# A change to a kernel

A Trainium2 kernel in raw Bass. Each change is traced through the code before it is run; then its result is given, and at the end why.

## The inputs

From the reference program:

~~~python
kernel_name = 'mk_macaron_d1_jaxref_r8_023bc1'
_drawn_inputs = setup_inputs
def setup_inputs(seed: int=0):
    np.random.seed(seed)
    _w = jnp.asarray
    def _L0_attn_setup():
        import jax, jax.numpy as jnp
        import numpy as np
        KEY_DIM = 16
        key = jax.random.key(seed)
        k1, k2, k3, k4, k5 = jax.random.split(key, 5)
        B, N, D, H, KD, VD = (2, 256, 128, 16, 16, 64)
        return {'x': jax.random.normal(k1, (B, N, D), dtype=jnp.float32), 'query_proj': jax.random.normal(k2, (H, KD, D), dtype=jnp.float32) * 0.02, 'key_proj': jax.random.normal(k3, (H, KD, D), dtype=jnp.float32) * 0.02, 'value_proj': jax.random.normal(k4, (H, VD, D), dtype=jnp.float32) * 0.02, 'output_proj': jax.random.normal(k5, (D, H, VD), dtype=jnp.float32) * 0.02}
    _L0_attn_in = _L0_attn_setup()
    def _L0_ffn_setup():
        import jax, jax.numpy as jnp
        import numpy as np
        NS, L, H = (8, 256, 128)
        M, E, K = (512, 8, 2)
        EPS = 1e-09
        key = jax.random.key(seed)
        ks = jax.random.split(key, 5)
        s = 0.02
        return {'x': jax.random.normal(ks[0], (NS, L, H), jnp.float32), 'Wr': jax.random.normal(ks[1], (H, E), jnp.float32) * s, 'br': jnp.zeros((E,), jnp.float32), 'W1': jax.random.normal(ks[2], (E, H, M), jnp.float32) * s, 'b1': jnp.zeros((E, M), jnp.float32), 'W2': jax.random.normal(ks[3], (E, M, H), jnp.float32) * s, 'b2': jnp.zeros((E, H), jnp.float32)}
    _L0_ffn_in = _L0_ffn_setup()
    _d = {'L0_attn_x': _L0_attn_in['x'], 'L0_attn_query_proj': _L0_attn_in['query_proj'], 'L0_attn_key_proj': _L0_attn_in['key_proj'], 'L0_attn_value_proj': _L0_attn_in['value_proj'], 'L0_attn_output_proj': _L0_attn_in['output_proj'], 'L0_ffn_Wr': _L0_ffn_in['Wr'], 'L0_ffn_br': _L0_ffn_in['br'], 'L0_ffn_W1': _L0_ffn_in['W1'], 'L0_ffn_b1': _L0_ffn_in['b1'], 'L0_ffn_W2': _L0_ffn_in['W2'], 'L0_ffn_b2': _L0_ffn_in['b2']}
    _x0 = _d['L0_attn_x']
    _d['L0_attn_x'] = jax.random.normal(jax.random.fold_in(jax.random.key(seed), 1), (2, 1024, 128), dtype=_x0.dtype)
    del _x0
    return _d
def setup_inputs(seed=0):
    import zlib
    import numpy as np
    out = dict(_drawn_inputs(seed))
    spreads = {'L0_ffn_br': (0.0, 0.1), 'L0_ffn_b1': (0.0, 0.469), 'L0_ffn_b2': (0.0, 0.1)}
    factors = {'L0_attn_query_proj': 8.0,
     'L0_attn_key_proj': 8.0,
     'L0_attn_value_proj': 8.0,
     'L0_attn_output_proj': 8.0}
    for name, (base, spread) in spreads.items():
        noise = np.random.default_rng([zlib.crc32(name.encode()), seed]).standard_normal(out[name].shape)
        drawn = base * np.exp(spread * noise) if base else spread * noise
        out[name] = jnp.asarray(drawn.astype(out[name].dtype))
    for name, factor in factors.items():
        out[name] = (out[name] * factor).astype(out[name].dtype)
    return out
~~~

## The kernel

This version passes the check below.

~~~python
import concourse.bass as bass
from concourse import mybir
from contextlib import ExitStack
F32 = mybir.dt.float32
F32R = mybir.dt.float32r
ALU = mybir.AluOpType
ACT = mybir.ActivationFunctionType
AX = mybir.AxisListType
P = 128
D = 128
B, N = 2, 1024
TOK = B * N
NT = TOK // P
GR = TOK // 512
TPG = NT // GR
E, M = 8, 512
MC = M // P
H, KD, VD = 16, 16, 64
MT = N // P
NP = H // 2
PAIRS = B * NP
STEPS = PAIRS * MT
ERING, VRING, SLOTS = 8, 4, 3
LEAD = 5
LN_EPS = 1e-5
EPS = 1e-9
SCALE = float(KD) ** -0.5
C_ID, C_PRI = 0, P
C_W = P + E
def macaron_kernel(nc, x, cst, wqk, wv, wo, wr, br, w1, b1, w2, b2, out):
    ctx = ExitStack()
    with ctx:
        def sem(name):
            return ctx.enter_context(nc.semaphore(name))
        def sb(name, shape, dt, stack=ctx):
            return stack.enter_context(nc.sbuf_tensor(name, shape, dt))
        ps = ctx.enter_context(nc.psum_tensor("ps", [P, 8 * 512], F32))
        def bank(b, n=1):
            return ps[:, b * 512:(b + n) * 512]
        xt = sb("xt", [P, NT, D], F32)
        xhi = sb("xhi", [P, TOK], F32R)
        xlo = sb("xlo", [P, TOK], F32R)
        xn = sb("xn", [P, 2, TPG, D], F32)
        consts = sb("consts", [P, C_W], F32)
        ident = consts[:, C_ID:C_ID + P]
        priority = consts[:, C_PRI:C_PRI + E]
        stats = sb("stats", [P, NT, 6], F32)
        mv = sb("mv", [P, NT, 2], F32)
        rstd = sb("rstd", [P, NT], F32)
        mark = sb("mark", [P, 8], F32)
        mhalf = sb("mhalf", [P, TPG], F32)
        wr_sb = sb("wr_sb", [P, E], F32)
        br_sb = sb("br_sb", [P, E], F32)
        b1_sb = sb("b1_sb", [P, 2, MC], F32)
        b2_sb = sb("b2_sb", [P, E], F32)
        w1raw = sb("w1raw", [P, 2, M], F32)
        w2raw = sb("w2raw", [P, 2, MC * D], F32)
        w1hi = sb("w1hi", [P, 2, M], F32R)
        w1lo = sb("w1lo", [P, 2, M], F32R)
        w2hi = sb("w2hi", [P, 2, MC * D], F32R)
        w2lo = sb("w2lo", [P, 2, MC * D], F32R)
        ffn = ExitStack()
        gb = sb("gb", [P, 2, TOK], F32, ffn)
        hf = sb("hf", [P, MC, 512], F32, ffn)
        hhi = sb("hhi", [P, 2, MC, 512], F32R, ffn)
        xf = sb("xf", [P, TOK], F32, ffn)
        hlo = sb("hlo", [P, 2, MC, 512], F32R, ffn)
        ysc = sb("ysc", [P, 2, 512], F32, ffn)
        pr = sb("pr", [P, NT, E], F32, ffn)
        gw = sb("gw", [P, NT, E], F32, ffn)
        pick = sb("pick", [P, 2, NT, E], F32, ffn)
        rest = sb("rest", [P, NT, E], F32, ffn)
        rcol = sb("rcol", [P, NT], F32, ffn)
        col = sb("col", [P, NT], F32, ffn)
        gte = sb("gte", [P, E, NT], F32, ffn)
        gT = sb("gT", [P, P], F32, ffn)
        acc = sb("acc", [P, TOK], F32, ffn)
        ffn.close()
        att = ExitStack()
        oT1 = ExitStack()
        oT_b1 = sb("oT_b1", [P, NP, N], F32, oT1)
        oT1.close()
        V = sb("V", [P, NT, H * VD], F32, att)
        oT_b0 = sb("oT_b0", [P, NP, N], F32, att)
        oT = (oT_b0, oT_b1)
        qs = sb("qs", [P, 2, N], F32R, att)
        ks = sb("ks", [P, 2, N], F32R, att)
        wo_sb = sb("wo_sb", [P, NP, D], F32, att)
        vs = sb("vs", [P, VRING, 2 * VD], F32, att)
        nmax = sb("nmax", [P, ERING], F32, att)
        esum = sb("esum", [P, ERING], F32, att)
        rsum = sb("rsum", [P, 2 * VRING], F32, att)
        early = ExitStack()
        sthi = sb("sthi", [P, 4, 512], F32R, early)
        stlo = sb("stlo", [P, 4, 512], F32R, early)
        wqkraw = sb("wqkraw", [P, 4 * P], F32, early)
        wqkhi = sb("wqkhi", [P, 4 * P], F32R, early)
        wqklo = sb("wqklo", [P, 4 * P], F32R, early)
        wvraw = sb("wvraw", [P, H * VD], F32, early)
        wvhi = sb("wvhi", [P, H * VD], F32R, early)
        wvlo = sb("wvlo", [P, H * VD], F32R, early)
        early.close()
        ef = sb("ef", [P, ERING, N], F32, att)
        att.close()
        qkd = nc.dram_tensor("qk_parts", [2, H, 2, KD, TOK], F32, kind="Internal").ap()
        gd = [nc.dram_tensor(f"gates{f}", [P, P], F32, kind="Internal").ap() for f in range(2)]
        x_v = x.rearrange("b n d -> (b n) d").rearrange("(g t p) d -> g p t d", g=GR, p=P)
        out_v = out.rearrange("b n d -> (b n) d").rearrange("(g t p) d -> g p t d", g=GR, p=P)
        s_x = [sem(f"s_x{g}") for g in range(GR)]
        s_cst = sem("s_cst")
        s_fill = sem("s_fill")
        s_out = sem("s_out")
        class Norm:
            def __init__(self, k, src):
                self.k, self.src = k, src
                self.back = sem(f"n{k}_back")
                self.res = sem(f"n{k}_res")
                self.st = sem(f"n{k}_st")
                self.mv = sem(f"n{k}_mv")
                self.eps = sem(f"n{k}_eps")
                self.rstd = sem(f"n{k}_rstd")
                self.xn = sem(f"n{k}_xn")
                self.fwd = sem(f"n{k}_fwd")
                self.x32 = sem(f"n{k}_x32")
                self.hi = sem(f"n{k}_hi")
                self.lo = sem(f"n{k}_lo")
        norms = [Norm(0, None), Norm(1, acc), Norm(2, None), Norm(3, acc)]
        def back_bank(n, g):
            return g if n.k == 2 else (4, 5, 0, 1)[g]
        def back_pe(pe, n, g):
            for t in range(TPG):
                at = (g * TPG + t) * P
                last = nc.tensor.transpose(bank(back_bank(n, g))[:, t * P:(t + 1) * P], n.src[:, at:at + P], ident)
            last.then_inc(n.back, 1)
        def residual_dve(dve, n, g):
            dve.wait_ge(n.back, g - 1 if n.k == 2 else g + 1)
            xg = xt[:, g * TPG:(g + 1) * TPG, :]
            nc.vector.tensor_tensor(xg, xg, bank(back_bank(n, g)).rearrange("p (t d) -> p t d", d=D),
                                    ALU.add).then_inc(n.res, 1)
        def forward_pe(pe, n, g):
            pe.wait_ge(n.xn, g + 1)
            if g >= 2:
                pe.wait_ge(n.lo, g - 1)
            for t in range(TPG):
                last = nc.tensor.transpose(bank(6 + g % 2)[:, t * P:(t + 1) * P], xn[:, g % 2, t, :], ident)
            last.then_inc(n.fwd, 1)
        def norm_pe(pe, n, F):
            for g in range(GR + 1):
                if g < GR:
                    forward_pe(pe, n, g)
                if g > 0:
                    logits_pe(pe, F, g - 1)
        def high_act(act, n, g):
            cols = slice(g * 512, (g + 1) * 512)
            act.wait_ge(n.fwd, g + 1)
            if n.k != 1:
                nc.scalar.activation(xf[:, cols], bank(6 + g % 2), ACT.Copy).then_inc(n.x32, 1)
            nc.scalar.activation(xhi[:, cols], bank(6 + g % 2), ACT.Copy).then_inc(n.hi, 1)
        def norm_act(act, n):
            for g in range(GR):
                high_act(act, n, g)
        def norm_pool(pool, n):
            for g in range(GR):
                r = rstd[:, g * TPG:(g + 1) * TPG]
                pool.wait_ge(n.mv, g + 1)
                nc.gpsimd.tensor_scalar(r, mv[:, g * TPG:(g + 1) * TPG, 1], LN_EPS, None, ALU.add).then_inc(n.eps, 1)
                pool.wait_ge(n.eps, g + 1)
                nc.gpsimd.tensor_tensor(r, r, mhalf[:, :], ALU.pow).then_inc(n.rstd, 1)
        def statistics_dve(dve, n, g):
            if n.k == 0:
                dve.wait_ge(s_x[g], 16)
            elif n.k == 2 and g < 2:
                dve.wait_ge(s_res, TPG * (g + 1))
            else:
                residual_dve(dve, n, g)
                dve.wait_ge(n.res, g - 1 if n.k == 2 else g + 1)
            for t in range(g * TPG, (g + 1) * TPG):
                last = nc.vector.bn_stats(stats[:, t, :], xt[:, t, :])
            last.then_inc(n.st, 1)
            dve.wait_ge(n.st, g + 1)
            for t in range(g * TPG, (g + 1) * TPG):
                last = nc.vector.bn_aggr(mv[:, t, :], stats[:, t, :])
            last.then_inc(n.mv, 1)
        def scaled_dve(dve, n, g):
            dve.wait_ge(n.rstd, g + 1)
            if g >= 2:
                dve.wait_ge(n.fwd, g - 1)
            for t in range(TPG):
                a = g * TPG + t
                last = nc.vector.tensor_scalar(xn[:, g % 2, t, :], xt[:, a, :], mv[:, a, 0:1], rstd[:, a:a + 1],
                                               ALU.subtract, ALU.mult)
            last.then_inc(n.xn, 1)
        def low_dve(dve, n, g):
            cols = slice(g * 512, (g + 1) * 512)
            dve.wait_ge(n.hi, g + 1)
            nc.vector.tensor_tensor(xlo[:, cols], bank(6 + g % 2), xhi[:, cols].bitcast(F32),
                                    ALU.subtract).then_inc(n.lo, 1)
        def norm_dve(dve, n):
            done = 2 if n.k == 2 else 0
            for g in range(done, GR + 2):
                if g < GR:
                    statistics_dve(dve, n, g)
                if done <= g - 1 < GR:
                    scaled_dve(dve, n, g - 1)
                if g >= 2:
                    low_dve(dve, n, g - 2)
        class Ffn:
            def __init__(self, f, n, after):
                self.f, self.n, self.after = f, n, after
                self.logit = sem(f"f{f}_logit")
                self.sh = sem(f"f{f}_sh")
                self.ex = sem(f"f{f}_ex")
                self.lg = sem(f"f{f}_lg")
                self.chain = sem(f"f{f}_chain")
                self.g = sem(f"f{f}_g")
                self.gT = sem(f"f{f}_gT")
                self.gTs = sem(f"f{f}_gTs")
                self.gd = sem(f"f{f}_gd")
                self.acc0 = sem(f"f{f}_acc0")
                self.whi = sem(f"f{f}_whi")
                self.wready = sem(f"f{f}_wready")
                self.h = sem(f"f{f}_h")
                self.gelu = sem(f"f{f}_gelu")
                self.hi = sem(f"f{f}_hi")
                self.lo = sem(f"f{f}_lo")
                self.y = sem(f"f{f}_y")
                self.scaled = sem(f"f{f}_scaled")
                self.acc = sem(f"f{f}_acc")
                self.w = [sem(f"f{f}_w{u}") for u in range(2)]
                self.gb = [sem(f"f{f}_gb{u}") for u in range(2)]
                self.b1 = [sem(f"f{f}_b1{u}") for u in range(2)]
        ffns = [Ffn(0, norms[0], norms[1]), Ffn(1, norms[2], norms[3])]
        Y0 = A0 = 2
        S0 = L0 = 4
        SKEW = 3
        def load_expert(q, F, e, u):
            q.dma_start(w1raw[:, u, :], w1[bass.ds(e, 1), :, :].rearrange("a p n -> (a p) n")).then_inc(F.w[u], 16)
            q.dma_start(w2raw[:, u, :], w2[bass.ds(e, 1), :, :].rearrange("a p n -> (a p) n")).then_inc(F.w[u], 16)
        def load_gates(q, F, e, u):
            src = gd[F.f].rearrange("a b -> (a b)").rearrange("(e n) -> e n", e=E)[bass.ds(e, 1), :]
            q.dma_start(gb[:, u, :], src.broadcast_to([P, TOK])).then_inc(F.gb[u], 16)
        def load_bias(q, F, e, u):
            q.dma_start(b1_sb[:, u, :], b1[bass.ds(e, 1), :, :].rearrange("a p n -> (a p) n")).then_inc(F.b1[u], 16)
        def first_weights_sync(sp, F):
            for e in range(2):
                load_expert(sp, F, e, e)
                load_bias(sp, F, e, e)
        def first_weights_act(act, F):
            act.wait_ge(F.w[0], 32)
            high_weights(F, 0)
        def first_weights_pool(pool, F):
            pool.wait_ge(F.whi, 1)
            low_weights(F, 0)
        def high_weights(F, u):
            nc.scalar.activation(w1hi[:, u, :], w1raw[:, u, :], ACT.Copy)
            nc.scalar.activation(w2hi[:, u, :], w2raw[:, u, :], ACT.Copy).then_inc(F.whi, 1)
        def low_weights(F, u):
            nc.gpsimd.tensor_tensor(w1lo[:, u, :], w1raw[:, u, :], w1hi[:, u, :].bitcast(F32), ALU.subtract)
            nc.gpsimd.tensor_tensor(w2lo[:, u, :], w2raw[:, u, :], w2hi[:, u, :].bitcast(F32),
                                    ALU.subtract).then_inc(F.wready, 1)
        def ffn_sync(sp, F):
            sp.wait_ge(F.gTs, 1)
            sp.dma_start(gd[F.f], gT[:, :]).then_inc(F.gd, 16)
            sp.wait_ge(F.gd, 16)
            for e in range(2):
                load_gates(sp, F, e, e)
            with sp.Fori(0, E // 2 - 1) as i:
                for u in range(2):
                    sp.wait_ge(F.wready, i * 2 + (u + 1))
                    load_expert(sp, F, i * 2 + (u + 2), u)
                for u in range(2):
                    sp.wait_ge(F.gelu, i * 32 + 16 * (u + 1))
                    load_bias(sp, F, i * 2 + (u + 2), u)
                    sp.wait_ge(F.scaled, i * 8 + (S0 + 4 * (u + 1)))
                    load_gates(sp, F, i * 2 + (u + 2), u)
        def ffn_units(eng, body):
            body(0, True, False)
            with eng.Fori(1, E // 2 - 1) as i:
                body(i, False, False)
            body(E // 2 - 1, False, True)
        def next_expert(i, s):
            return s % GR == 0 and not (isinstance(i, int) and i == E // 2 - 1 and s >= GR)
        def logits_pe(pe, F, g):
            pe.wait_ge(F.n.x32, g + 1)
            for t in range(g * TPG, (g + 1) * TPG):
                last = nc.tensor.matmul(bank(5)[:, t * E:(t + 1) * E], xf[:, t * P:(t + 1) * P], wr_sb[:, :],
                                        start=True, stop=True)
            last.then_inc(F.logit, 1)
        def ffn_pe(pe, F):
            pe.wait_ge(F.n.lo, GR)
            def hidden(i, s, mc):
                u, tt = (s // GR) % 2, s % GR
                if tt == 0 and mc == 0:
                    pe.wait_ge(F.wready, i * 2 + (s // GR + 1))
                if not (isinstance(i, int) and i == 0 and s == 0):
                    pe.wait_ge(F.gelu, i * 32 + (4 * s + mc - 3))
                w = slice(mc * P, (mc + 1) * P)
                cols = slice(tt * 512, (tt + 1) * 512)
                nc.tensor.matmul(bank(mc), w1lo[:, u, w], xhi[:, cols], start=True, stop=False)
                nc.tensor.matmul(bank(mc), w1hi[:, u, w], xlo[:, cols], start=False, stop=False)
                nc.tensor.matmul(bank(mc), w1hi[:, u, w], xhi[:, cols], start=False, stop=True).then_inc(F.h, 1)
            def output(i, s, mc):
                u, tt = s // GR, s % GR
                if mc == 0:
                    pe.wait_ge(F.scaled, i * 8 + (s + S0 - 3))
                pe.wait_ge(F.lo, i * 32 + (4 * s + mc + 1 + L0))
                w = slice(mc * D, (mc + 1) * D)
                y = bank(4 + s % 4)
                nc.tensor.matmul(y, w2lo[:, u, w], hhi[:, s % 2, mc, :], start=(mc == 0), stop=False)
                nc.tensor.matmul(y, w2hi[:, u, w], hlo[:, s % 2, mc, :], start=False, stop=False)
                last = nc.tensor.matmul(y, w2hi[:, u, w], hhi[:, s % 2, mc, :], start=False, stop=(mc == MC - 1))
                if mc == MC - 1:
                    last.then_inc(F.y, 1)
            for mc in range(MC):
                hidden(0, 0, mc)
            def body(i, first, last):
                for s in range(2 * GR):
                    if first and s == 2:
                        pe.wait_ge(F.g, 1)
                        nc.tensor.transpose(bank(7)[:, 0:P], gte[:, :, :].rearrange("p e t -> p (e t)"),
                                            ident).then_inc(F.gT, 1)
                    for mc in range(MC):
                        if not (last and s == 2 * GR - 1):
                            hidden(i, s + 1, mc)
                        if first and s == 3 and mc == 0:
                            pe.wait_ge(F.gTs, 1)
                        output(i, s, mc)
            ffn_units(pe, body)
            pe.wait_ge(F.gelu, GR * E * MC)
            for g in range(GR):
                pe.wait_ge(F.acc, A0 + GR * (E - 1) + g + 1)
                back_pe(pe, F.after, g)
        def ffn_act(act, F):
            act.wait_ge(F.sh, 1)
            nc.scalar.activation(pr[:, :, :], pr[:, :, :], ACT.Exp).then_inc(F.ex, 1)
            def front(i, s):
                u = s // GR % 2
                if s % GR == 0:
                    act.wait_ge(F.b1[u], i * 16 + (s // (2 * GR) + 1) * 16)
                for mc in range(MC):
                    act.wait_ge(F.h, i * 32 + (4 * s + mc + 1))
                    act.wait_ge(F.lo, i * 32 + (4 * s + mc + 1))
                    nc.scalar.activation(hf[:, mc, :], bank(mc), ACT.Gelu,
                                         bias=b1_sb[:, u, mc:mc + 1]).then_inc(F.gelu, 1)
            def back(i, s):
                if next_expert(i, s):
                    u = (s // GR + 1) % 2
                    e = i * 2 + s // GR
                    act.wait_ge(F.y, e * 4 + Y0)
                    act.wait_ge(F.w[u], (i + (s // GR + 1) // 2) * 32 + 32)
                    high_weights(F, u)
            def body(i, first, last):
                for s in range(2 * GR):
                    if not (last and s == 2 * GR - 1):
                        front(i, s + 1)
                    back(i, s)
            front(0, 0)
            ffn_units(act, body)
        def ffn_pool(pool, F):
            nc.gpsimd.memset(acc[:, :], 0.0).then_inc(F.acc0, 1)
            if F.f == 0:
                first_weights_pool(pool, F)
                att_weights_pool(pool)
            def body(i, first, last):
                for s in range(2 * GR):
                    tt = s % GR
                    pool.wait_ge(F.scaled, i * 8 + (s + 1 + S0))
                    a = acc[:, tt * 512:(tt + 1) * 512]
                    nc.gpsimd.tensor_tensor(a, a, ysc[:, s % 2, :], ALU.add).then_inc(F.acc, 1)
                    if tt == GR - 2 and not last:
                        pool.wait_ge(F.whi, i * 2 + (s // GR + 3))
                        low_weights(F, s // GR)
            pool.wait_ge(F.whi, 2)
            low_weights(F, 1)
            pool.wait_ge(F.acc0, 1)
            ffn_units(pool, body)
        def ffn_dve(dve, F):
            dve.wait_ge(F.logit, GR)
            nc.vector.tensor_tensor(pr[:, :, :], bank(5)[:, 0:NT * E].rearrange("p (t e) -> p t e", e=E),
                                    br_sb[:, :].unsqueeze(1).broadcast_to([P, NT, E]), ALU.add).then_inc(F.lg, 1)
            dve.wait_ge(F.lg, 1)
            nc.vector.tensor_reduce(col[:, :], pr[:, :, :], AX.X, ALU.max).then_inc(F.lg, 1)
            dve.wait_ge(F.lg, 2)
            nc.vector.tensor_tensor(pr[:, :, :], pr[:, :, :], col[:, :].unsqueeze(2).broadcast_to([P, NT, E]),
                                    ALU.subtract).then_inc(F.sh, 1)
            nc.vector.memset(mark[:, 0 + 4 * F.f:1 + 4 * F.f], 0.0).then_inc(F.scaled, S0)
            nc.vector.memset(mark[:, 1 + 4 * F.f:2 + 4 * F.f], 0.0).then_inc(F.acc, A0)
            nc.vector.memset(mark[:, 2 + 4 * F.f:3 + 4 * F.f], 0.0).then_inc(F.y, Y0)
            nc.vector.memset(mark[:, 3 + 4 * F.f:4 + 4 * F.f], 0.0).then_inc(F.lo, L0)
            def router():
                count = [0]
                def link(ins):
                    count[0] += 1
                    ins.then_inc(F.chain, 1)
                def linked():
                    dve.wait_ge(F.chain, count[0])
                def over(t):
                    return t.unsqueeze(2).broadcast_to([P, NT, E])
                dve.wait_ge(F.ex, 1)
                link(nc.vector.tensor_reduce(col[:, :], pr[:, :, :], AX.X, ALU.add))
                yield
                linked()
                link(nc.vector.reciprocal(rcol[:, :], col[:, :]))
                yield
                linked()
                link(nc.vector.tensor_tensor(pr[:, :, :], pr[:, :, :], over(rcol[:, :]), ALU.mult))
                for k in range(2):
                    src = (pr, rest)[k]
                    one = pick[:, k, :, :]
                    yield
                    linked()
                    link(nc.vector.tensor_reduce(col[:, :], src[:, :, :], AX.X, ALU.max))
                    yield
                    linked()
                    link(nc.vector.tensor_tensor(one, src[:, :, :], over(col[:, :]), ALU.is_equal))
                    yield
                    linked()
                    link(nc.vector.tensor_tensor(gw[:, :, :], one, priority.unsqueeze(1).broadcast_to([P, NT, E]),
                                                 ALU.mult))
                    yield
                    linked()
                    link(nc.vector.tensor_reduce(col[:, :], gw[:, :, :], AX.X, ALU.max))
                    yield
                    linked()
                    link(nc.vector.tensor_tensor(one, gw[:, :, :], over(col[:, :]), ALU.is_equal))
                    if k == 0:
                        yield
                        linked()
                        link(nc.vector.scalar_tensor_tensor(rest[:, :, :], one, -2.0, pr[:, :, :], ALU.mult, ALU.add))
                yield
                linked()
                link(nc.vector.tensor_tensor(gw[:, :, :], pick[:, 0, :, :], pick[:, 1, :, :], ALU.add))
                yield
                linked()
                link(nc.vector.tensor_tensor(gw[:, :, :], gw[:, :, :], pr[:, :, :], ALU.mult))
                for last in range(2):
                    yield
                    linked()
                    link(nc.vector.tensor_reduce(col[:, :], gw[:, :, :], AX.X, ALU.add))
                    yield
                    linked()
                    link(nc.vector.tensor_scalar(col[:, :], col[:, :], EPS, None, ALU.add))
                    yield
                    linked()
                    link(nc.vector.reciprocal(rcol[:, :], col[:, :]))
                    yield
                    linked()
                    if not last:
                        link(nc.vector.tensor_tensor(gw[:, :, :], gw[:, :, :], over(rcol[:, :]), ALU.mult))
                nc.vector.scalar_tensor_tensor(gte[:, :, :].rearrange("p e t -> p t e"), gw[:, :, :], 0.5,
                                               over(rcol[:, :]), ALU.mult, ALU.mult).then_inc(F.g, 1)
            def front(i, s, gates=iter(())):
                dve.wait_ge(F.y, i * 8 + (s + Y0 - 1))
                for mc in range(MC):
                    dve.wait_ge(F.gelu, i * 32 + (4 * s + mc + 1))
                    nc.vector.tensor_copy(hhi[:, s % 2, mc, :], hf[:, mc, :]).then_inc(F.hi, 1)
                    next(gates, None)
                    dve.wait_ge(F.hi, i * 32 + (4 * s + mc + 1))
                    nc.vector.tensor_tensor(hlo[:, s % 2, mc, :], hf[:, mc, :], hhi[:, s % 2, mc, :].bitcast(F32),
                                            ALU.subtract).then_inc(F.lo, 1)
                    next(gates, None)
            def back(i, s):
                u, tt = s // GR, s % GR
                if tt == 0:
                    dve.wait_ge(F.gb[u], i * 16 + 16)
                dve.wait_ge(F.y, i * 8 + (s + 1 + Y0))
                dve.wait_ge(F.acc, i * 8 + (s + A0 - 1))
                nc.vector.scalar_tensor_tensor(ysc[:, s % 2, :], bank(4 + s % 4), b2_sb[:, bass.ds(i * 2 + u, 1)],
                                               gb[:, u, tt * 512:(tt + 1) * 512], ALU.add,
                                               ALU.mult).then_inc(F.scaled, 1)
            def body(i, first, last):
                for s in range(2 * GR):
                    if not (last and s + SKEW >= 2 * GR):
                        front(i, s + SKEW)
                    back(i, s)
            gates = router()
            for _ in range(3):
                next(gates)
            for s in range(SKEW):
                front(0, s, gates)
            for _ in gates:
                pass
            dve.wait_ge(F.gT, 1)
            nc.vector.tensor_copy(gT[:, :], bank(7)[:, 0:P]).then_inc(F.gTs, 1)
            ffn_units(dve, body)
        s_wv = sem("s_wv")
        s_wqk = sem("s_wqk")
        s_whi = sem("s_whi")
        s_wlo = sem("s_wlo")
        s_qk = sem("s_qk")
        s_qkhi = sem("s_qkhi")
        s_qklo = sem("s_qklo")
        s_st = [sem(f"s_st{u}") for u in range(4)]
        s_v = sem("s_v")
        s_va = sem("s_va")
        s_wo = sem("s_wo")
        s_pair = [sem(f"s_pair{u}") for u in range(2)]
        s_s = sem("s_s")
        s_max = sem("s_max")
        s_exp = sem("s_exp")
        s_rs = sem("s_rs")
        s_vs = sem("s_vs")
        s_av = [sem(f"s_av{half}") for half in range(2)]
        s_o = [sem(f"s_o{half}") for half in range(2)]
        s_op = sem("s_op")
        s_res = sem("s_res")
        V_BANKS = (4, 5, 0, 1)
        UNITS = [(what, hg, g) for g in range(GR) for what in range(2) for hg in range(2)]
        PAIR_DMAS = 6
        HEADS = 2 * STEPS
        def slot_bank(u):
            return 2 * (u % SLOTS)
        def first_step(k):
            return k * MT
        def last_step(k):
            return k * MT + MT - 1
        def att_weights_sync(sp):
            sp.dma_start(wqkraw[:, :], wqk).then_inc(s_wqk, 16)
            sp.dma_start(wvraw[:, :], wv).then_inc(s_wv, 16)
            sp.dma_start(wo_sb[:, :, :], wo.rearrange("(p hh) v d -> (hh v) p d", hh=2)).then_inc(s_wo, 16)
        def att_weights_act(act):
            act.wait_ge(s_wqk, 16)
            nc.scalar.activation(wqkhi[:, :], wqkraw[:, :], ACT.Copy).then_inc(s_whi, 1)
            act.wait_ge(s_wv, 16)
            nc.scalar.activation(wvhi[:, :], wvraw[:, :], ACT.Copy).then_inc(s_whi, 1)
        def att_weights_pool(pool):
            pool.wait_ge(s_whi, 1)
            nc.gpsimd.tensor_tensor(wqklo[:, :], wqkraw[:, :], wqkhi[:, :].bitcast(F32), ALU.subtract).then_inc(s_wlo, 1)
            pool.wait_ge(s_whi, 2)
            nc.gpsimd.tensor_tensor(wvlo[:, :], wvraw[:, :], wvhi[:, :].bitcast(F32), ALU.subtract).then_inc(s_wlo, 1)
        def att_sync(sp):
            def load_pair(k):
                b, p = divmod(k, NP)
                u = k % 2
                cols = slice(b * N, (b + 1) * N)
                for hh in range(2):
                    for part in range(2):
                        rows = slice(hh * 64 + 2 * part * KD, hh * 64 + 2 * (part + 1) * KD)
                        src = qkd[0, 2 * p + hh:2 * p + hh + 1, part, :, cols].broadcast_to([2, KD, N])
                        sp.dma_start(qs[rows, u, :].bitcast(F32), src).then_inc(s_pair[u], 16)
                    rows = slice(hh * 64, hh * 64 + 64)
                    src = qkd[1, 2 * p + hh, :, :, cols].rearrange("c k n -> (c k) n")
                    src = src.unsqueeze(0).broadcast_to([2, 2 * KD, N])
                    sp.dma_start(ks[rows, u, :].bitcast(F32), src).then_inc(s_pair[u], 16)
            def stage(n):
                what, hg, g = UNITS[n]
                sp.wait_ge(s_qklo, n + 1)
                rows = slice(hg * 8, hg * 8 + 8)
                for part, st in enumerate((sthi, stlo)):
                    dst = qkd[what, rows, part, :, g * 512:(g + 1) * 512]
                    sp.dma_start(dst, st[:, n % 4, :].bitcast(F32)).then_inc(s_st[n % 4], 16)
            early_units = len(UNITS) * 3 // 4
            for n in range(early_units):
                stage(n)
            for u in range(4):
                sp.wait_ge(s_st[u], 32 * len(UNITS) // B // 4)
            load_pair(0)
            for n in range(early_units, len(UNITS)):
                stage(n)
            load_pair(1)
            for u in range(4):
                sp.wait_ge(s_st[u], 32 * len(UNITS) // 4)
            for k in range(2, PAIRS):
                sp.wait_ge(s_s, 2 * first_step(k - 1))
                load_pair(k)
        def att_pe(pe):
            n = norms[1]
            for g in range(2):
                forward_pe(pe, n, g)
            pe.wait_ge(s_wlo, 2)
            def values(unit):
                t, half = divmod(unit, 2)
                if unit == 2:
                    pe.wait_ge(n.res, GR)
                if unit >= 4:
                    pe.wait_ge(s_va, unit - 3)
                w = slice(half * 512, (half + 1) * 512)
                cols = slice(t * P, (t + 1) * P)
                o = bank(V_BANKS[unit % 4])
                nc.tensor.matmul(o, xlo[:, cols], wvhi[:, w], start=True, stop=False)
                nc.tensor.matmul(o, xhi[:, cols], wvlo[:, w], start=False, stop=False)
                nc.tensor.matmul(o, xhi[:, cols], wvhi[:, w], start=False, stop=True).then_inc(s_v, 1)
            for u, (what, hg, g) in enumerate(UNITS):
                if what == 0 and hg == 0:
                    pe.wait_ge(n.lo, g + 1)
                if u >= 2:
                    pe.wait_ge(s_qklo, u - 1)
                cols = slice(g * 512, (g + 1) * 512)
                w = slice((what * 2 + hg) * P, (what * 2 + hg + 1) * P)
                o = bank(2 + u % 2)
                nc.tensor.matmul(o, wqklo[:, w], xhi[:, cols], start=True, stop=False)
                nc.tensor.matmul(o, wqkhi[:, w], xlo[:, cols], start=False, stop=False)
                nc.tensor.matmul(o, wqkhi[:, w], xhi[:, cols], start=False, stop=True).then_inc(s_qk, 1)
                values(u)
                if u % 4 == 1 and g < 2:
                    forward_pe(pe, n, g + 2)
            for unit in range(len(UNITS), 2 * NT):
                values(unit)
            pe.wait_ge(s_va, 2 * NT)
            pe.wait_ge(s_qklo, len(UNITS))
            pe.wait_ge(s_wo, 16)
            def scores(u):
                if u >= HEADS:
                    return
                t, x = divmod(u, 2)
                k, m = divmod(t, MT)
                if m == 0 and x == 0:
                    pe.wait_ge(s_pair[k % 2], 16 * PAIR_DMAS * (k // 2 + 1))
                if u >= SLOTS:
                    pe.wait_ge(s_exp, u - SLOTS + 1)
                rows = slice(x * 64, (x + 1) * 64)
                for half in range(2):
                    last = nc.tensor.matmul(bank(slot_bank(u) + half), ks[rows, k % 2, m * P:(m + 1) * P],
                                            qs[rows, k % 2, half * 512:(half + 1) * 512], start=True, stop=True)
                last.then_inc(s_s, 1)
            def products(t, half):
                k, m = divmod(t, MT)
                pe.wait_ge(s_exp, 2 * t + 2)
                pe.wait_ge(s_vs, t + 1)
                if m == 0 and k > 0:
                    pe.wait_ge(s_o[half], k)
                if half == 1 and m == 0 and k >= NP:
                    pe.wait_ge(s_res, k - NP + 1)
                for x in range(2):
                    last = nc.tensor.matmul(bank(6 + half)[x * VD:(x + 1) * VD, :], vs[:, t % VRING, x * VD:(x + 1) * VD],
                                            ef[:, (2 * t + x) % ERING, half * 512:(half + 1) * 512],
                                            start=(m == 0), stop=(m == MT - 1))
                last.then_inc(s_av[half], 1)
            def outproj(b, j, o):
                for p in range(NP):
                    last = nc.tensor.matmul(o, oT[b][:, p, j * P:(j + 1) * P], wo_sb[:, p, :],
                                            start=(p == 0), stop=(p == NP - 1))
                return last
            for u in range(LEAD):
                scores(u)
            for t in range(STEPS):
                scores(2 * t + LEAD)
                products(t, 0)
                k, m = divmod(t, MT)
                if m == 0 and k >= NP:
                    pe.wait_ge(s_o[0], k)
                    pe.wait_ge(s_o[1], k)
                    outproj(0, k - NP, bank(7)[:, 0:D]).then_inc(s_op, 1)
                scores(2 * t + LEAD + 1)
                products(t, 1)
            for g in range(2, GR):
                pe.wait_ge(s_o[g - 2], PAIRS)
                for tt in range(TPG):
                    last = outproj(1, (g - 2) * TPG + tt, bank(back_bank(norms[2], g))[:, tt * D:(tt + 1) * D])
                last.then_inc(norms[2].back, 1)
        def att_act(act):
            for g in range(2):
                high_act(act, norms[1], g)
            def values(unit):
                t, half = divmod(unit, 2)
                act.wait_ge(s_v, unit + 1)
                nc.scalar.activation(V[:, t, half * 512:(half + 1) * 512], bank(V_BANKS[unit % 4]),
                                     ACT.Copy).then_inc(s_va, 1)
            for n, (what, hg, g) in enumerate(UNITS):
                act.wait_ge(s_qk, n + 1)
                if n >= 4:
                    act.wait_ge(s_st[n % 4], 32 * (n // 4))
                nc.scalar.activation(sthi[:, n % 4, :], bank(2 + n % 2), ACT.Copy,
                                     scale=(SCALE, 1.0)[what]).then_inc(s_qkhi, 1)
                values(n)
                if n % 4 == 1 and g < 2:
                    high_act(act, norms[1], g + 2)
            for unit in range(len(UNITS), 2 * NT):
                values(unit)
            def exps(u):
                c = u % ERING
                act.wait_ge(s_max, u + 1)
                if u >= ERING:
                    act.wait_ge(s_av[1], (u - ERING) // 2 + 1)
                nc.scalar.activation(ef[:, c, :], bank(slot_bank(u), 2), ACT.Exp, bias=nmax[:, c:c + 1],
                                     accum_out=esum[:, c:c + 1]).then_inc(s_exp, 1)
            def second_half(k):
                b, p = divmod(k, NP)
                act.wait_ge(s_av[1], last_step(k) + 1)
                nc.scalar.activation(oT[b][:, p, 512:1024], bank(7), ACT.Copy).then_inc(s_o[1], 1)
            for u in range(4):
                act.wait_ge(s_st[u], 32 * len(UNITS) // 4)
            for u in range(HEADS):
                exps(u)
                for k in range(PAIRS - 1):
                    if u == 2 * last_step(k) + 5:
                        second_half(k)
            second_half(PAIRS - 1)
        def att_dve(dve):
            n = norms[1]
            statistics_dve(dve, n, 0)
            statistics_dve(dve, n, 1)
            scaled_dve(dve, n, 0)
            statistics_dve(dve, n, 2)
            scaled_dve(dve, n, 1)
            low_dve(dve, n, 0)
            statistics_dve(dve, n, 3)
            low_dve(dve, n, 1)
            scaled_dve(dve, n, 2)
            for u, (what, hg, g) in enumerate(UNITS):
                dve.wait_ge(s_qkhi, u + 1)
                nc.vector.scalar_tensor_tensor(stlo[:, u % 4, :], bank(2 + u % 2), (SCALE, 1.0)[what],
                                               sthi[:, u % 4, :].bitcast(F32), ALU.mult,
                                               ALU.subtract).then_inc(s_qklo, 1)
                if u == 1:
                    scaled_dve(dve, n, 3)
                if u % 4 == 2 and g < 2:
                    low_dve(dve, n, g + 2)
            def maxima(u):
                c = u % ERING
                dve.wait_ge(s_s, u + 1)
                nc.vector.tensor_reduce(nmax[:, c:c + 1], bank(slot_bank(u), 2), AX.X, ALU.max,
                                        negate=True).then_inc(s_max, 1)
            def inverses(t):
                c, r = 2 * t % ERING, 2 * (t % VRING)
                dve.wait_ge(s_exp, 2 * t + 2)
                nc.vector.reciprocal(rsum[:, r:r + 2], esum[:, c:c + 2]).then_inc(s_rs, 1)
            def first_half(k):
                b, p = divmod(k, NP)
                dve.wait_ge(s_av[0], last_step(k) + 1)
                nc.vector.tensor_copy(oT[b][:, p, 0:512], bank(6)).then_inc(s_o[0], 1)
            def residual(j):
                dve.wait_ge(s_op, j + 1)
                nc.vector.tensor_tensor(xt[:, j, :], xt[:, j, :], bank(7)[:, 0:D], ALU.add).then_inc(s_res, 1)
            for u in range(HEADS):
                maxima(u)
                if u % 2 == 1 and u >= 3:
                    inverses((u - 3) // 2)
                for k in range(PAIRS - 1):
                    if u == 2 * last_step(k) + 5:
                        first_half(k)
                    if k >= NP - 1 and u == 2 * first_step(k + 1) + 6:
                        residual(k - NP + 1)
            inverses(STEPS - 1)
            for g in range(2):
                statistics_dve(dve, norms[2], g)
            first_half(PAIRS - 1)
            for g in range(2):
                scaled_dve(dve, norms[2], g)
        def att_pool(pool):
            for t in range(STEPS):
                k, m = divmod(t, MT)
                b, p = divmod(k, NP)
                r = 2 * (t % VRING)
                pool.wait_ge(s_rs, t + 1)
                if t >= VRING:
                    pool.wait_ge(s_av[1], t - VRING + 1)
                nc.gpsimd.tensor_tensor(vs[:, t % VRING, :].rearrange("q (h v) -> q h v", h=2),
                                        V[:, b * MT + m, p * 2 * VD:(p + 1) * 2 * VD].rearrange("q (h v) -> q h v", h=2),
                                        rsum[:, r:r + 2].unsqueeze(2).broadcast_to([P, 2, VD]),
                                        ALU.mult).then_inc(s_vs, 1)
        block = ctx.enter_context(nc.Block())
        @block.sync
        def _(sp):
            sp.dma_start(xt[:, 0:TPG, :], x_v[0]).then_inc(s_x[0], 16)
            sp.dma_start(consts[:, :], cst).then_inc(s_cst, 16)
            for g in range(1, GR):
                sp.dma_start(xt[:, g * TPG:(g + 1) * TPG, :], x_v[g]).then_inc(s_x[g], 16)
            sp.dma_start(wr_sb[:, :], wr).then_inc(s_cst, 16)
            sp.dma_start(br_sb[:, :], br.unsqueeze(0).broadcast_to([P, E])).then_inc(s_cst, 16)
            sp.dma_start(b2_sb[:, :], b2).then_inc(s_cst, 16)
            first_weights_sync(sp, ffns[0])
            att_weights_sync(sp)
            ffn_sync(sp, ffns[0])
            att_sync(sp)
            first_weights_sync(sp, ffns[1])
            ffn_sync(sp, ffns[1])
            for g in range(GR):
                sp.wait_ge(norms[3].res, g + 1)
                sp.dma_start(out_v[g], xt[:, g * TPG:(g + 1) * TPG, :]).then_inc(s_out, 16)
            sp.wait_ge(s_out, 16 * GR)
            for F in ffns:
                sp.wait_ge(F.gd, 16)
        @block.gpsimd
        def _(pool):
            nc.gpsimd.memset(mhalf[:, :], -0.5).then_inc(s_fill, 1)
            pool.wait_ge(s_fill, 1)
            norm_pool(pool, norms[0])
            ffn_pool(pool, ffns[0])
            norm_pool(pool, norms[1])
            att_pool(pool)
            first_weights_pool(pool, ffns[1])
            norm_pool(pool, norms[2])
            ffn_pool(pool, ffns[1])
        @block.scalar
        def _(act):
            act.wait_ge(s_cst, 64)
            first_weights_act(act, ffns[0])
            norm_act(act, norms[0])
            att_weights_act(act)
            ffn_act(act, ffns[0])
            att_act(act)
            first_weights_act(act, ffns[1])
            norm_act(act, norms[2])
            ffn_act(act, ffns[1])
        @block.vector
        def _(dve):
            dve.wait_ge(s_cst, 64)
            norm_dve(dve, norms[0])
            ffn_dve(dve, ffns[0])
            att_dve(dve)
            norm_dve(dve, norms[2])
            ffn_dve(dve, ffns[1])
            for g in range(GR):
                residual_dve(dve, norms[3], g)
        @block.tensor
        def _(pe):
            pe.wait_ge(s_cst, 64)
            norm_pe(pe, norms[0], ffns[0])
            ffn_pe(pe, ffns[0])
            att_pe(pe)
            norm_pe(pe, norms[2], ffns[1])
            ffn_pe(pe, ffns[1])
def kernel(L0_attn_x, L0_attn_query_proj, L0_attn_key_proj, L0_attn_value_proj, L0_attn_output_proj,
           L0_ffn_Wr, L0_ffn_br, L0_ffn_W1, L0_ffn_b1, L0_ffn_W2, L0_ffn_b2):
    import numpy as np
    import concourse.bacc as bacc
    from concourse.bass_utils import run_bass_kernel_spmd
    query = np.asarray(L0_attn_query_proj).reshape(KD, H, D).transpose(1, 0, 2)
    key = np.asarray(L0_attn_key_proj)
    consts = np.zeros((P, C_W), np.float32)
    consts[:, C_ID:C_ID + P] = np.eye(P)
    consts[:, C_PRI:] = E - np.arange(E)
    arrays = {
        "x": L0_attn_x,
        "cst": consts,
        "wqk": np.concatenate([query.reshape(H * KD, D), key.reshape(H * KD, D)]).T,
        "wv": np.asarray(L0_attn_value_proj).reshape(H * VD, D).T,
        "wo": np.asarray(L0_attn_output_proj).transpose(1, 2, 0),
        "wr": L0_ffn_Wr,
        "br": L0_ffn_br,
        "w1": L0_ffn_W1,
        "b1": np.asarray(L0_ffn_b1).reshape(E, MC, P).transpose(0, 2, 1),
        "w2": np.asarray(L0_ffn_W2).reshape(E, MC, P, D).transpose(0, 2, 1, 3).reshape(E, P, MC * D),
        "b2": np.asarray(L0_ffn_b2).T,
    }
    nc = bacc.Bacc("TRN2", target_bir_lowering=False, num_devices=1)
    feed, args = {}, []
    for name, a in arrays.items():
        a = np.ascontiguousarray(a)
        feed[f"in_{name}"] = a
        args.append(nc.dram_tensor(f"in_{name}", a.shape, F32, kind="ExternalInput").ap())
    args.append(nc.dram_tensor("out_0", (B, N, D), F32, kind="ExternalOutput").ap())
    macaron_kernel(nc, *args)
    return run_bass_kernel_spmd(nc, [feed], core_ids=[0]).results[0]["out_0"]
~~~

## The check

Each version is built for the chip and then run in the instruction-level simulator with its race detector on. The run must end, and the outputs must be finite and agree with the reference within bounds. A version can fail by a data race, a semaphore race, a deadlock, NaN or inf, wrong values, a read of memory that it has not written, or a refusal by the build. The simulator fills memory that was never written with NaN and refuses most reads of bytes that still belong to an earlier tile.

## Change 1, to the kernel above

~~~diff
--- before.py
+++ after.py
@@ -607,7 +607,7 @@
                 if m == 0 and x == 0:
                     pe.wait_ge(s_pair[k % 2], 16 * PAIR_DMAS * (k // 2 + 1))
                 if u >= SLOTS:
-                    pe.wait_ge(s_exp, u - SLOTS + 1)
+                    pe.wait_ge(s_max, u - SLOTS + 1)
                 rows = slice(x * 64, (x + 1) * 64)
                 for half in range(2):
                     last = nc.tensor.matmul(bank(slot_bank(u) + half), ks[rows, k % 2, m * P:(m + 1) * P],
@@ -635,13 +635,13 @@
                 scores(u)
             for t in range(STEPS):
                 scores(2 * t + LEAD)
+                scores(2 * t + LEAD + 1)
                 products(t, 0)
                 k, m = divmod(t, MT)
                 if m == 0 and k >= NP:
                     pe.wait_ge(s_o[0], k)
                     pe.wait_ge(s_o[1], k)
                     outproj(0, k - NP, bank(7)[:, 0:D]).then_inc(s_op, 1)
-                scores(2 * t + LEAD + 1)
                 products(t, 1)
             for g in range(2, GR):
                 pe.wait_ge(s_o[g - 2], PAIRS)
@@ -670,9 +670,7 @@
             def exps(u):
                 c = u % ERING
                 act.wait_ge(s_max, u + 1)
-                if u >= ERING:
-                    act.wait_ge(s_av[1], (u - ERING) // 2 + 1)
-                nc.scalar.activation(ef[:, c, :], bank(slot_bank(u), 2), ACT.Exp, bias=nmax[:, c:c + 1],
+                nc.scalar.activation(ef[:, c, :], ef[:, c, :], ACT.Exp, scale=-1.0, bias=nmax[:, c:c + 1],
                                      accum_out=esum[:, c:c + 1]).then_inc(s_exp, 1)
             def second_half(k):
                 b, p = divmod(k, NP)
@@ -709,8 +707,10 @@
             def maxima(u):
                 c = u % ERING
                 dve.wait_ge(s_s, u + 1)
-                nc.vector.tensor_reduce(nmax[:, c:c + 1], bank(slot_bank(u), 2), AX.X, ALU.max,
-                                        negate=True).then_inc(s_max, 1)
+                if u >= ERING:
+                    dve.wait_ge(s_av[1], (u - ERING) // 2 + 1)
+                nc.vector.tensor_scalar(ef[:, c, :], bank(slot_bank(u), 2), -1.0, None, ALU.mult, ALU.min,
+                                        accum_out=nmax[:, c:c + 1]).then_inc(s_max, 1)
             def inverses(t):
                 c, r = 2 * t % ERING, 2 * (t % VRING)
                 dve.wait_ge(s_exp, 2 * t + 2)
~~~

### Trace

1. Hunks in order.
- `scores`: bank reuse now waits `s_max` at `u - SLOTS + 1`, not `s_exp`. Banks 0-5.
- PE loop: `scores(2 * t + LEAD + 1)` moves ahead of `products(t, 0)` and the output projection.
- `exps`: the `s_av[1]` wait goes. The input becomes `ef[:, c, :]`, in place, with `scale=-1.0`.
- `maxima`: gains the `s_av[1]` wait. A `tensor_scalar` writes the negated scores into `ef` and the minimum into `nmax`.

2. Arithmetic. `ef` = -s, and `nmax` = min(-s) = -max(s). The exponential takes -1·(-s) - max = s - max, as before. This assumes that `ALU.min` reduces into `accum_out` with no second scalar; the Trainium skill does not say how the builder spells that, though it does list a `tensor_scalar` with accumulator output. PSUM read by VectorE and fp32 SBUF write are legal.

3. Bank reuse. Does anyone but DVE still read a score bank? `exps` now reads `ef` only. scores(3) rewrites banks 0,1 and waits `s_max >= 1`, which is maxima(0) complete. scores(255) waits 253, maxima(252), also bank 0. The tail projections into banks 2,3 wait `s_o[0] >= 16`, incremented by `first_half(15)` on DVE after all maxima, themselves completed before every exponential. Closed by the new wait.

4. Slot reuse inside the ring. maxima(8) writes `ef` slot 0 and `nmax` column 0 after `s_av[1] >= 1`. `products(0, 1)` waited `s_exp >= 2` and `s_vs >= 1`, so exps(0), exps(1), the matmul reads and the `esum` read through `inverses(0)` are past. maxima(9) needs 1 as well, maxima(255) needs (247)//2+1 = 124, products(123). exps(8) inherits this through `s_max >= 9`. Closed.

5. Can the new order lock? At t=0, scores(5) and scores(6) need `s_max` 3 and 4, and maxima 0-3 have no ring wait. At t=64 (k=8), scores(133), scores(134) need 131 and 132; maxima(131) needs `s_av[1] >= 62`, already issued. `first_half(7)` and `second_half(7)` follow u=131, and need products of step 63. maxima(134) needs `s_av[1] >= 64`; `residual(0)` then waits `s_op >= 1`, whose projection needs only `s_o` 8, and `products(64, 0)` whose inverse follows u=131. maxima(136) needs `s_av[1] >= 65`, after the residual. At t=127 both score calls return at once. No cycle.

6. `ef` has a new first writer: DVE instead of ACT. Who used those bytes before? `early.close()` precedes `ef = sb("ef", ...)`, so `ef` starts where `sthi` started. `sthi` is 4·512·4 = 8192 bytes and `stlo` another 8192. An `ef` slot is 4096 bytes: slots 0,1 cover `sthi`, slots 2,3 cover `stlo`. maxima(0) therefore writes over `sthi` entries 0 and 1.

7. The readers of `sthi` and `stlo` include the DMAs in `stage(n)`, counted by `s_st[n % 4]`, 32 per unit. With 16 units each slot ends at 128. ACT holds `act.wait_ge(s_st[u], 32 * len(UNITS) // 4)`, i.e. 128, before exps(0). That wait used to protect the first write of `ef`; DVE has no such wait. Does another chain reach maxima(0)?
- maxima(0) waits `s_s >= 1`, so scores(0), which waits `s_pair[0] >= 96`, `s_qklo >= 16`, `s_va >= 32`.
- `load_pair(0)` is issued after `s_st >= 32*16//2//4` = 64, covering units 0-7.
- ACT reaches `s_va` 32 after its ring waits `32 * (n // 4)`; for n=12..15 that is 96, covering units 0-11.
- `s_qklo >= 16` proves DVE has written `stlo`, not that DMAs have read it.
Units 12-15 (counts 96 to 128) are in no chain. They are issued after `load_pair(0)` on SP, and the Trainium skill ("DMA: Bandwidth & Descriptors") says only the full completion semaphore orders a DMA's data; queue placement does not.

8. So the DMA of unit 12, reading `sthi[:, 0, :]`, and maxima(0), writing `ef[:, 0, :]`, are unordered. Maxima 1-3 likewise meet units 14,15 of `sthi` and 12-15 of `stlo`: none depends on an exponential, since scores(3) now waits only `s_max`. In time the DMAs may well finish while PE works through the values units 16-31, so numbers may be right, but no wait establishes it.

9. Slots 4-7 overlay the `wqk` and `wv` buffers. PE's matmul reads precede scores(0) in program order and complete in it; the Pool and ACT reads are behind `s_wlo >= 2`. Those close.

10. Forecast: ring, banks and loop order hold. The riskiest new access, the DVE write of `ef` slots 0-3, lost the `s_st` 128 guard that stays only on ACT. The missing edge exists on every schedule, so the detector should report a data race first. The lesser doubt is the builder's acceptance of the accumulator form.

Verdict before the run: it fails with a data race (chance of passing: 6 in 100).

### Result

The version failed with a data race.

~~~text
RaceCondition: Single-core race (core 0)
WRITE(ef) without proper synchronization with prior op READ(sthi) that updates s_st0 to 112, but this WRITE only waited on s_st0 >= 96. The prior op is SDMA packets on HWDGE queue of SP (qSPDynamicHW) engines 0,1,2,3,4,5,6,7 (#74 on engine 0).
Prior Instruction I-186 :  SP DMACopy wait:S[s_qklo]>=13 out=[dt.float32@qk_parts_set+1536:[[65536, 8], [2048, 16], [1, 512]]] in=[dt.float32@sthi_set:[[2048, 128], [1, 1], [1, 512]]] queue=qSPDynamicHW mode=Copy oob_is_err=True cce_op=AluOpType.bypass single_packet=False ant_dge_precooked=False  update:S[s_st0]+=16
Current Instruction I-3396 : DVE TensorScalarPtr wait:S[s_s]>=1 out=[dt.float32@ef_set:[[8192, 128], [1, 1024]], dt.float32@nmax_set:[[8, 128], [1, 1]]] in=[dt.float32@ps_set:[[4096, 128], [1, 1024]], -1] op0=AluOpType.mult reverse0=False op1=AluOpType.min reverse1=False apply_transpose=False is_tensor_scalar_addr=False is_scalar_tensor_tensor=False is_tensor_tensor_scan=False negate_second_output=False  update:S[s_max]++1
~~~

## Trying a fix

Steps 6 to 8 found this: I-186 is unit 12's `sthi` DMA (`s_qklo`>=13), I-3396 is `maxima(0)`. Its chain covers `s_st0` only to 96, short of 112. DVE must wait for 128 on all four `s_st` before `maxima(0)`.

~~~diff
--- before.py
+++ after.py
@@ -723,4 +723,6 @@
                 dve.wait_ge(s_op, j + 1)
                 nc.vector.tensor_tensor(xt[:, j, :], xt[:, j, :], bank(7)[:, 0:D], ALU.add).then_inc(s_res, 1)
+            for u in range(4):
+                dve.wait_ge(s_st[u], 32 * len(UNITS) // 4)
             for u in range(HEADS):
                 maxima(u)
~~~

Each `s_st` receives eight increments of 16, so 128 covers every DMA read of `sthi` and `stlo`, and no slot of `ef` is written earlier. SP issues them once `s_qklo` reaches 16, which DVE supplies before the new waits, so they cannot lock. Ring waits cover `nmax`, `esum` and later `ef` reuse. The remaining doubt is the value left by the `ALU.min` accumulator; the build accepted its form. Chance of passing: 88 in 100.

The patched version passed the check.

The run confirms that 128 on all four `s_st` before the first maximum removes the race, and that the `ALU.min` accumulator gives right values in the simulator; the patched version was not run on a chip. The patch cures the fault. It orders slightly more than the first write needs: `maxima(0)` overwrites only `sthi` entries 0 and 1, yet waits for all four counts. ACT's own wait is now redundant, since each exponential waits on `s_max`.

## Why change 1 failed

The rule that decides the case is that an engine's overwrite must wait, directly or through a chain, for the completion of each DMA that reads the old bytes. The message and the Trainium skill's page on DMA support it. Before the change ACT wrote `ef` first, behind its wait for 128 on each `s_st`. A chip lacks the order too. Whether the DMAs of units 12-15 would ever be late enough to stage wrong query or key data is not run.

The trace in hindsight. Step 7 decided it, with the overlay from step 6.

Step 3 has two false phrases. "The tail projections into banks 2,3 wait `s_o[0] >= 16`": bank 2 does, but bank 3 (g=3) waits `s_o[1]` 16 and has the other only through PE order. "themselves completed before every exponential": maxima(8) waits `s_av[1]` 1, so it follows exps(0) and exps(1). Each maximum precedes only its own exponential and later ones. The bank conclusion still holds.

Step 2 left the accumulator form open. The build took `op1=AluOpType.min`, and the patched version supports the arithmetic and the absence of deadlock found in step 5. No second fault showed.

To carry over. When a change moves the first write of a buffer that overlays freed staging memory to another engine, check that the new writer, directly or through a chain, waits for the completion of every DMA that reads the old bytes, and not only for a ring wait one lap short.
